# A change to a kernel

A Trainium2 kernel in raw Bass. Each change is traced through the code before it is run; then its result is given, and at the end why.

## The inputs

From the reference program:

~~~python
kernel_name = 'mk_adaln_attn_ffn_d1_seqx_r8_7fe160'
~~~

The reference program's inputs, by name, type and shape:

~~~text
x: float32 [128, 32, 512]
itok_B_0_15: int32 [128]
itok_B_8_3872: int32 [128]
L0_cond_weights: float32 [16, 32, 32]
L0_attn_Wq_c: float32 [192, 512]
L0_attn_bq_c: float32 [192]
L0_attn_Wq_up: float32 [6144, 192]
L0_attn_bq_up: float32 [6144]
L0_attn_Wkv_c: float32 [128, 512]
L0_attn_bkv_c: float32 [128]
L0_attn_Wkv_up: float32 [8192, 64]
L0_attn_bkv_up: float32 [8192]
L0_attn_Wo: float32 [512, 128]
L0_attn_bo: float32 [512]
L0_cond2_log_dt: float32 [32]
L0_cond2_C: float32 [32, 64, 2]
L0_cond2_log_A_real: float32 [32, 64]
L0_cond2_A_imag: float32 [32, 64]
L0_cond2_D: float32 [32]
L0_ffn_qweight: int32 [512, 384]
L0_ffn_weight_scale: float32 [512, 1]
L0_ffn_weight_zero_point: float32 [512, 1]
L0_ffn_bias: float32 [512]
~~~

## The kernel

This version passes the check below. Parts that the changes do not touch are left out, as marked.

~~~python
from contextlib import ExitStack
import math
import concourse.bass as bass
from concourse import mybir
F32 = mybir.dt.float32
F32R = mybir.dt.float32r
I32 = mybir.dt.int32
ALU = mybir.AluOpType
ACT = mybir.ActivationFunctionType
AX = mybir.AxisListType
P = 128
B, C, T = 128, 32, 512
NH = 32
QL, KVL, NOPE, ROPE, VH = 192, 64, 128, 64, 128
QH = NOPE + ROPE
NCOND = 16
NMODE = 64
TT = T // P
QUADS = NH // 4
NPAIR = NH // 2
SCALE = 1.0 / math.sqrt(QH)
HALF = T // 2
# ... lines 23 to 25 left out
NS = B // SB
GH = NH // 2
GP = GH // 2
NU = 2 * NS
MAGIC = 1.5 * 2.0 ** 23
# ... lines 31 to 34 left out
PI_HI = 6.28125
PI_MID = math.floor((2 * math.pi - PI_HI) * 2.0 ** 20) / 2.0 ** 20
PI_LO = 2 * math.pi - PI_HI - PI_MID
PI_IN = 3.1415925
LA, LC = 16, 32
# ... lines 40 to 50 left out
def f(ap):
    return ap.bitcast(F32)
# ... lines 53 to 56 left out
    chain(dve.scalar_tensor_tensor(out=x, in0=k, scalar=-LN2_HI, in1=x, op0=ALU.mult, op1=ALU.add))
    chain(dve.scalar_tensor_tensor(out=x, in0=k, scalar=-LN2_LO, in1=x, op0=ALU.mult, op1=ALU.add))
    chain(dve.tensor_scalar(poly, x, 1.0 / math.factorial(8), None, ALU.mult))
    for c in range(7, 3, -1):
        chain(dve.scalar_tensor_tensor(out=poly, in0=poly, scalar=1.0 / math.factorial(c), in1=x,
                                       op0=ALU.add, op1=ALU.mult))
def exp_ended(dve, chain, x, k, e2, poly):
    for c in range(3, 0, -1):
        chain(dve.scalar_tensor_tensor(out=poly, in0=poly, scalar=1.0 / math.factorial(c), in1=x,
                                       op0=ALU.add, op1=ALU.mult))
# ... lines 67 to 69 left out
    chain(dve.scalar_tensor_tensor(out=k, in0=poly, scalar=1.0, in1=two_k, op0=ALU.add, op1=ALU.mult))
    chain(dve.tensor_tensor(poly, poly, two_k, ALU.mult))
    chain(dve.scalar_tensor_tensor(out=poly, in0=two_k, scalar=-1.0, in1=poly, op0=ALU.add, op1=ALU.add))
# ... lines 73 to 75 left out
    for part in (PI_HI, PI_MID, PI_LO):
        chain(dve.scalar_tensor_tensor(out=theta, in0=k, scalar=-part, in1=theta, op0=ALU.mult, op1=ALU.add))
# ... lines 78 to 92 left out
def build(nc, d, out):
    mem = Memory(nc)
    scratch_taps = [nc.dram_tensor(f"taps_scratch{n}", (C, KROW), F32, kind="Internal").ap() for n in range(2)]
    ps = mem.ctx.enter_context(nc.psum_tensor("ps", [P, 8, 512], F32))
# ... lines 97 to 99 left out
    HC = 8
    ident = t("ident", [P, P])
    columns = t("columns", [P, 8])
    bq_c, bkv_c, bv_sum, l_pos = columns[:, 0:2], columns[:, 2:3], columns[:, 3:4], columns[:, 4:5]
    m_bias = t("m_bias", [P, NH])
    row_stat = t("row_stat", [P, 4, 2 * GP])
# ... lines 106 to 139 left out
    wvT_high = t("wvT_high", [P, NPAIR, P], F32R, at=wvT_at)
    wvT_low = t("wvT_low", [P, NPAIR, P], F32R, at=wvT_at + 8 * KB)
# ... lines 142 to 144 left out
    z_high = t("z_high", [P, 4, GP, P], F32R, at=zh_at)
    z_low = t("z_low", [P, 4, GP, P], F32R, at=zl_at)
    pT = t("pT", [P, 4, 2, GP, C], at=zl_at + 8 * KB)
    sc = t("sc", [P, 4, 2, GP, C], at=sc_at)
    pT_low = t("pT_low", [P, 4, 2, GP, C], F32R, at=sc_at)
    pT_high = t("pT_high", [P, 4, 2, GP, C], F32R, at=ph_at)
# ... lines 151 to 191 left out
    R, RX = 6, 10
    sc_last = t("sc_last", [P, 4, 2, 2, 4, C], at=wcT_at)
    pT_low_last = t("pT_low_last", [P, 4, 2, 2, 4, C], F32R, at=wcT_at)
    pT_last = t("pT_last", [P, 4, 2, 4, C], at=h_at + 4 * KB)
    pT_high_last = t("pT_high_last", [P, 4, 2, 2, 4, C], F32R, at=ph_at)
    qw = t("qw", [P, TT, 3 * P], I32, at=wcT_at)
    un = t("un", [P, P, 4], I32, at=wcT_at + 6 * KB)
    mask = t("mask", [P, TT, B], at=wcT_at + 8 * KB)
    len_i = t("len_i", [P, B], I32, at=wcT_at + 10 * KB)
    len_f = t("len_f", [P, B], at=wcT_at + 10 * KB + 512)
# ... lines 202 to 206 left out
    wfT_a = t("wfT_a", [P, TT, HALF], F32R, at=m_at)
    wfT_b = t("wfT_b", [P, TT, HALF + 2], F32R, at=m_at + 4 * KB)
    s_row = t("s_row", [P, T], at=m_at + 8 * KB + 32)
    z_row = t("z_row", [P, T], at=m_at + 32 * KB)
    c_row = t("c_row", [P, T], at=m_at + 34 * KB)
    x_s = [t(f"x_s{n}", [B, T], at=(m_at + (24 + 2 * n) * KB if n < 4 else m_at + (28 + 2 * n) * KB if n < 6 else
                                    zh_at + (2 * n - 12) * KB)) for n in range(RX)]
# ... lines 214 to 225 left out
    y_high = [t(f"y_high{n}", [P, TT, B], F32R, at=zl_at + (4 + 2 * n) * KB) for n in range(2)]
    y_low = [t(f"y_low{n}", [P, TT, B], F32R, at=qt_at + (24 + 2 * n) * KB) for n in range(2)]
    y_sum = [t(f"y_sum{n}", [B, 1], at=wcT_at + 11 * KB + 128 + 32 * n) for n in range(2)]
    res = [t(f"res{n}", [B, T], at=(qt_at + (28 + 2 * n) * KB if n < 2 else m_at + 46 * KB)) for n in range(3)]
# ... lines 230 to 233 left out
    attention_names = ("x_loaded c_loaded h_ready h_high_done h_low_done q_ready kv_ready "
                       "qca_ready q_high_done q_crossed q_done q_copied kv_done ct_ready ct_high_done ct_done t_ready qt_done s_ready s_taken "
                       "max_done sub_done exp_done sum_done inv_done norm_done turn_done ph_done pl_done z_ready "
                       "zh_done zl_done out_done o_done qt_last").split()
    taps_names = ("ssm_in step ssm_const zero_ready sin_go sin_done par_ready par_turned parT_done turn_go turn_sin "
# ... lines 239 to 245 stand in the diff
    ring_toep = [mem.sem(f"ring_toep{n}") for n in range(R)]
    stored = [mem.sem(f"stored{n}") for n in range(3)]
    BT, BS, BZ, BO, BX = 0, 2, 4, 6, 7
# ... lines 249 to 251 left out
    SBANK = (BT, BT + 1, BS, BS + 1)
# ... lines 253 to 256 left out
    LAST_SBANK = (BS, BS + 1, BZ, BZ + 1)
    LATE_ZBANK = ((BO, BX), (BS, BS + 1), (BZ, BZ + 1), (BO, BX))
# ... lines 259 to 271 stand in the diff
    th_of = lambda hs: theta[:, hs, :].rearrange("p h (x c) -> p h x c", x=4)
# ... lines 273 to 281 left out
    with nc.Block() as block:
        @block.sync
        def _(sp):
# ... lines 285 to 362 left out
            def load_x1(c):
                sp.dma_start(x_s[c % RX][:], d["x"][:, c, :]).then_inc(ring_x[c % RX], 16)
# ... lines 365 to 367 left out
                    load_x1(c)
# ... lines 369 to 380 stand in the diff
            pool.iota(l_pos[:], pattern=[[0, 1]], base=0, channel_multiplier=1,
# ... lines 382 to 447 left out
            def chain(ins):
                steps[0] += 1
                ins.then_inc(s["pool_step"], 1)
# ... lines 451 to 457 stand in the diff
            def decayed(c):
                hs = slice(HC * c, HC * c + HC)
                th, tu = th_of(hs), turns
                wide = lambda n: parT[:, n, hs].unsqueeze(2).broadcast_to([P, HC, LA])
# ... lines 462 to 478 left out
            prob_low(6, 3)
# ... lines 480 to 486 stand in the diff
                    if u == LAST - 1 and n == 0:
# ... lines 488 to 501 stand in the diff
            def with_bo(c):
                pool.wait_ge(ring_x[c % RX], 16 * (c // RX + 1))
                pool.tensor_tensor(x_s[c % RX][:], x_s[c % RX][:], bo[:], ALU.add).then_inc(s["xb_done"], 1)
# ... lines 505 to 509 left out
            for c in range(C + LAG):
                if 0 <= c < C:
# ... lines 512 to 518 stand in the diff
                        pool.wait_ge(s["f_ready"], c - 3)
                    pool.tensor_tensor(y_low[q][:], y[q][:], f(y_high[q][:]), ALU.subtract).then_inc(s["yl_done"], 1)
# ... lines 521 to 523 left out
        def _(pe):
            def three(out, lh, ll, rh, rl, start=True, stop=True):
                pe.matmul(out, lh, rh, start=start, stop=False)
                pe.matmul(out, lh, rl, start=False, stop=False)
                return pe.matmul(out, ll, rh, start=False, stop=stop)
# ... lines 529 to 543 left out
            def project_ca(k):
                if k == 0:
                    pe.wait_ge(s["wcT_done"], 2)
                for tt in range(TT):
                    if tt % 2 == 0:
                        pe.wait_ge(s["h_low_done"], 4 * k + 3 + tt // 2)
                    mm = three(ps[:, BZ + 1, :], wcT_high[:, tt, 1, :], wcT_low[:, tt, 1, :], h_high[:, :, tt, :],
                               h_low[:, :, tt, :], tt == 0, tt == TT - 1)
                mm.then_inc(s["qca_ready"], 1)
            def project_ab(k):
                for tt in range(TT):
                    mm = three(ps[:, BX, :], wcT_high[:, tt, 0, :], wcT_low[:, tt, 0, :], h_high[:, :, tt, :],
                               h_low[:, :, tt, :], tt == 0, tt == TT - 1)
                mm.then_inc(s["q_ready"], 1)
            def project_kv(k):
                if k == 0:
                    pe.wait_ge(s["wcT_done"], 3)
                for tt in range(TT):
                    mm = three(ps[:, BZ, :], wcT_high[:, tt, 2, :], wcT_low[:, tt, 2, :], h_high[:, :, tt, :],
                               h_low[:, :, tt, :], tt == 0, tt == TT - 1)
# ... lines 564 to 569 stand in the diff
            def products(g):
# ... lines 571 to 667 left out
            def scores(u, n):
                pe.wait_ge(s["qt_done"], qt_count(u + 1, 0))
                if u >= 1:
# ... lines 671 to 678 stand in the diff
                    tok = slice((4 * n + b) * C, (4 * n + b + 1) * C)
                    for half in range(2):
# ... lines 681 to 683 left out
                mm.then_inc(s["s_ready"], 1)
# ... lines 685 to 708 left out
            def values_late(n):
                if n == 0:
                    pe.wait_ge(s["c_loaded"], 128 * NS)
                    pe.wait_ge(s["o_done"], 2 * (NS - 1))
                if n == 1:
                    pe.wait_ge(s["s_taken"], 4 * LAST + 4)
                if n == 3:
                    pe.wait_ge(s["zl_done"], 8 * (LAST - 1) + 2)
                pe.wait_ge(s["pl_done"], 4 * (LAST - 1) + n + 1)
                wide = lambda tile, b: tile[:, n, b].rearrange("p a n -> p (a n)")
                value_block(LATE_ZBANK[n], n, lambda b: ((0, wide(pT_high, b)), (1, wide(pT_high, b)), (0, wide(pT_low, b))))
# ... lines 720 to 750 left out
            def output(u, n):
                k, g = u // 2, u % 2
                if n == 0:
                    pe.wait_ge(s["zl_done"], 8 * u + 8)
                    if u == 0:
                        pe.wait_ge(s["parT_done"], 1)
                    if g == 0 and k >= 1:
                        pe.wait_ge(s["o_done"], 2 * k)
                for a in (2 * n, 2 * n + 1):
                    p = GP * g + a
                    mm = three(ps[:, BO, :], wvT_high[:, p, :], wvT_low[:, p, :],
# ... lines 762 to 767 stand in the diff
                    pe.wait_ge(s["q_done"], 10)
# ... lines 769 to 774 left out
            def turned_ffn(k):
# ... lines 776 to 782 left out
# ... lines 783 to 788 stand in the diff
# ... lines 789 to 807 left out
            pe.matmul(ps[64:P, BO, 64:64 + NH], bq_raw[:, NOPE:QH], ident[0:NH, 0:NH], start=True, stop=True)
            pe.matmul(ps[:, BO, 100:101], bkv_raw[:, NOPE:NOPE + VH], ones[:], start=True,
# ... lines 810 to 821 stand in the diff
            for g in range(4):
                fold(0, 4 * g, 4 * g + 4)
# ... lines 824 to 830 left out
            for u in range(1, LAST):
# ... lines 832 to 856 left out
                else:
# ... lines 858 to 868 left out
                    if u == 8:
# ... lines 870 to 892 stand in the diff
                if c < 4:
                    pe.wait_ge(s["ol_early"], 1)
                if c == 0:
                    pe.wait_ge(s["woT_done"], 1)
                    pe.wait_ge(s["zl_done"], 8 * NU)
# ... lines 898 to 913 left out
            def convolved(c):
# ... lines 915 to 921 left out
                for e in range(TT):
                    first, last = (1, TT + 1 - e) if e < TT - 1 else (0, 2)
                    out_ = ps[:, 4 + q, (TT - last + first) * P:T]
                    rows = slice(e * P, (e + 1) * P)
                    high, low = (tile[q][:, first:last, :].rearrange("p t b -> p (t b)") for tile in (x1T_high, x1T_low))
# ... lines 927 to 935 stand in the diff
                    pe.wait_ge(s["woT_done"], 1)
                    pe.wait_ge(s["one_ready"], 1)
# ... lines 938 to 946 stand in the diff
                if 0 <= c - 1 < C:
# ... lines 948 to 955 stand in the diff
# ... lines 956 to 959 left out
            act.dma_start(bq_c[:, 0:1], col(d["L0_attn_bq_c"][0:P])).then_inc(s["bias_in"], 16)
            act.dma_start(bq_c[0:64, 1:2], col(d["L0_attn_bq_c"][P:QL])).then_inc(s["bias_in"], 16)
# ... lines 962 to 982 left out
            def projected_kv(k):
                act.wait_ge(s["kv_ready"], k + 1)
                act.activation(kv[:], ps[:, BZ, :], ACT.Identity, bias=bkv_c[:, 0:1]).then_inc(s["kv_done"], 1)
# ... lines 986 to 990 left out
            def lat_taken(g):
                act.wait_ge(s["lat_ready"], g + 1)
                if g >= 2:
                    act.wait_ge(s["fold_ready"], g - 1)
                act.copy(lat[g % 2][:], ps[:, LAT_BANK[g], 0:2 * QL + 2].rearrange("p (a c) -> p a c", a=2)[:, :, 0:QL]
                         ).then_inc(s["lat_done"], 1)
# ... lines 997 to 1007 left out
            def fold(u, j0, j1):
                if u == 0 and j0 == 0:
                    act.wait_ge(s["wcT_ready"], 3)
                    act.wait_ge(s["taps_stored"], 32)
                    act.wait_ge(s["bias_done"], 2)
                for j in range(j0, j1):
                    h = GH * (u % 2) + j
                    if j == GH - 1 and 1 <= u < LAST:
                        continue
                    if u < 2 and j % 4 == 0:
                        act.wait_ge(s["mb_done"], 2 * (h // 4) + 2)
                    act.wait_ge(s["t_ready"], GH * u + j + 1)
                    act.activation(qt[:, j, :], ps[:, FOLD_BANK[(j // 2) % 2] + j % 2, :], ACT.Identity,
# ... lines 1021 to 1032 stand in the diff
                    act.wait_ge(s["fold_ready"], QUADS)
# ... lines 1034 to 1040 left out
            def output(k, n):
                act.wait_ge(s["out_done"], 2 * k + 2)
                if k == 3:
                    act.wait_ge(s["gf_ready"], 1)
                if k == 4:
                    act.wait_ge(s["taps_ready"], 2)
                    act.wait_ge(s["taps_stored"], 64)
                first = 16 * k + 8 * n
                act.activation(o_sum[:, :, first:first + 8].rearrange("p c b -> p b c"),
                               ps[:, BO, n * HT:(n + 1) * HT].rearrange("p (b c) -> p b c", b=8), ACT.Identity,
                               bias=bv_sum[:, 0:1]).then_inc(s["o_done"], 1)
# ... lines 1052 to 1057 left out
            def wo_high():
                act.wait_ge(s["woT_ready"], 1)
                act.copy(woT_high[:], ps[:, BX, :]).then_inc(s["woT_high_done"], 1)
            act.wait_ge(s["const_ready"], 2)
            act.copy(warm[:], ones[:])
            for m_ in range(3):
                act.wait_ge(s["wcT_ready"], m_ + 1)
                act.copy(wcT_high[:, :, m_, :],
# ... lines 1066 to 1076 stand in the diff
            for g in range(4):
                fold(0, 4 * g, 4 * g + 4)
# ... lines 1079 to 1173 left out
            fold(LAST, 6, 8)
            prob(LAST - 1, 2)
# ... lines 1176 to 1200 stand in the diff
            act.activation(o_high[0][:, :, EARLY:].rearrange("p c b -> p b c"),
                           ps[:, BO, :].rearrange("p (b c) -> p b c", b=SB)[:, :, 0:4], ACT.Identity,
# ... lines 1203 to 1206 left out
            def split(g):
                if g >= 2:
                    act.wait_ge(s["a_ready"], 4 * (g - 1))
                if g == 1:
                    act.wait_ge(s["o_done"], 2 * NS)
                act.copy(o_high[g % 2][:], o_sum[:, 4 * g:4 * g + 4, :]).then_inc(s["oh_done"], 1)
            for c in range(C + LAG):
# ... lines 1214 to 1222 left out
                if 0 <= c - 2 < C:
                    q = (c - 2) % 2
                    act.wait_ge(s["y_done"], c - 1)
                    if c - 2 >= 2:
                        act.wait_ge(s["f_ready"], c - 3)
# ... lines 1228 to 1238 stand in the diff
                ins.then_inc(s["step"], 1)
                dve.wait_ge(s["step"], steps[0])
# ... lines 1241 to 1259 left out
            def latent(k):
                dve.wait_ge(s["ct_high_done"], k + 1)
                dve.tensor_tensor(ctok[:, 1, :, :].rearrange("p g c -> p (g c)"), ps[:, BZ + 1, 0:4 * KVL],
                                  f(ctok[:, 0, :, :]).rearrange("p g c -> p (g c)"), ALU.subtract).then_inc(s["ct_done"], 1)
            def weights_low(g):
                dve.wait_ge(s["fold_high"], g + 1)
                pair = lambda tile: tile[:, 2 * g:2 * g + 2].rearrange("p a c n -> p a (c n)")
                dve.tensor_tensor(pair(m_low), ps[:, TURN_BANK[g]:TURN_BANK[g] + 2, 0:3 * P], f(pair(m_high)),
# ... lines 1268 to 1294 stand in the diff
                    dve.wait_ge(s["zh_done"], 8 * u + 2 * n + e + 1)
                    part = lambda tile: tile[:, n].rearrange("p a (b e c) -> p e b a c", b=2, e=2)[:, e]
                    dve.tensor_tensor(part(z_low), ps[:, banks[e], :].rearrange("p (b a c) -> p b a c", b=2, a=GP),
                                      f(part(z_high)), ALU.subtract).then_inc(s["zl_done"], 1)
# ... lines 1299 to 1330 left out
            def angles(first, last):
                for i in range(first, last):
                    angle_step(i // 12, i % 12)
            def bias_part(g):
                dve.wait_ge(s["lat_done"], g + 1)
                for e in range(2):
                    dve.tensor_copy(m_bias[0:64, 4 * g + e:4 * g + 4:2],
                                    ps[64 * e:64 * e + 64, LAT_BANK[g], QL:2 * QL + 2:QL + 1]).then_inc(s["mb_done"], 1)
# ... lines 1339 to 1385 left out
            dve.tensor_copy(wq_nope[:, :, QL], ps[:, BO, 0:NH]).then_inc(s["bq_copied"], 1)
            dve.tensor_copy(m_bias[64:P, :], ps[64:P, BO, 64:64 + NH]).then_inc(s["bias_done"], 1)
            dve.tensor_copy(bv_sum[:], ps[:, BO, 100:101]).then_inc(s["bias_done"], 1)
            mixed_low(0)
            mixed_low(1)
# ... lines 1391 to 1400 stand in the diff
# ... lines 1401 to 1460 left out
            for n in range(1, 4):
                normalised(0, n)
            dve.wait_ge(s["par_turned"], 1)
# ... lines 1464 to 1479 stand in the diff
                    pk = qw[:].rearrange("p t (g e) -> p t g e", e=3)
                    for k in range(TT):
# ... lines 1482 to 1484 left out
                        chain(dve.tensor_scalar(un[:, :, 3], pk[:, k, :, 2], 63, None, ALU.bitwise_and))
# ... lines 1486 to 1495 stand in the diff
                for n in range(4):
                    take_scores(u, n)
                if u % 2 == 0:
# ... lines 1499 to 1505 stand in the diff
                    angles(turn[0], turn[1])
# ... lines 1507 to 1523 left out
                if u == 8:
                    taps_taken(1)
                    dve.wait_ge(s["taps_done"], 2)
                    dve.tensor_tensor(taps[0:1, :, 0], taps[0:1, :, 0], d_row[:], ALU.add).then_inc(s["taps_done"], 1)
                    dve.wait_ge(s["taps_done"], 3)
# ... lines 1529 to 1555 stand in the diff
            dve.scalar_tensor_tensor(out=o_low[0][:, :, EARLY:].rearrange("p c b -> p b c"),
# ... lines 1557 to 1559 left out
                                     op1=ALU.subtract).then_inc(s["ol_done"], 1)
            dve.wait_ge(s["c_done"], 1)
            def split(g):
                dve.wait_ge(s["oh_done"], g + 1)
                dve.tensor_tensor(o_low[g % 2][:], o_sum[:, 4 * g:4 * g + 4, :], f(o_high[g % 2][:]),
                                  ALU.subtract).then_inc(s["ol_done"], 1)
            for c in range(C + LAG):
# ... lines 1567 to 1574 left out
                                      tiles(x_s[c % RX]), ALU.add).then_inc(s["x1_done"], 1)
                if c % 4 == 1 and c // 4 + 1 < C // 4:
                    split(c // 4 + 1)
                if 0 <= c - 1 < C:
# ... lines 1579 to 1582 left out
                    dve.tensor_tensor(x1T_low[q][:, 1:, :].rearrange("p t b -> p (t b)"), ps[:, 2 + q, :],
                                      f(x1T_high[q][:, 1:, :]).rearrange("p t b -> p (t b)"),
                                      ALU.subtract).then_inc(s["x1T_done"], 1)
                if 0 <= c - 2 < C:
                    q = (c - 2) % 2
                    dve.wait_ge(s["conv_ready"], c - 1)
                    if c - 2 >= 2:
# ... lines 1590 to 1604 stand in the diff
                    dve.scalar_tensor_tensor(out=acc, in0=two(c_row), scalar=y_sum[k % 2][:, 0:1],
# ... lines 1606 to 1611 stand in the diff
         "L0_attn_bo", "L0_cond2_log_dt", "L0_cond2_C", "L0_cond2_log_A_real", "L0_cond2_A_imag", "L0_cond2_D",
# ... lines 1613 to 1626 left out
~~~

## The check

Each version is built for the chip and then run in the instruction-level simulator with its race detector on. The run must end, and the outputs must be finite and agree with the reference within bounds. A version can fail by a data race, a semaphore race, a deadlock, NaN or inf, wrong values, a read of memory that it has not written, or a refusal by the build. The simulator fills memory that was never written with NaN and refuses most reads of bytes that still belong to an earlier tile.

## Change 1, to the kernel above

~~~diff
--- before.py
+++ after.py
@@ -239,7 +239,7 @@
                   "decay_go decay_done pool_step gf_ready taps_ready taps_done taps_stored").split()
     ffn_names = "ffn_in wo_in len_in one_ready row_in wf_ready wfT_ready wfT_done c_done oh_early ol_early woT_ready woT_high_done woT_done".split()
     channel_names = ("bias2_in xb_done oh_done ol_done a_ready x1_done x1b_done b_ready x1T_zero x1T_high_done x1T_done conv_ready y_done "
-                     "yh_done yl_done f_ready f_scaled sum_taken f_rested res_done").split()
+                     "yh_done yl_done f_half res_half f_ready f_scaled sum_taken f_rested res_done").split()
     s = {n: mem.sem(n) for n in weight_names + attention_names + taps_names + ffn_names + channel_names}
     gather_in = [mem.sem(f"gather_in{n}") for n in range(2)]
     ring_x = [mem.sem(f"ring_x{n}") for n in range(RX)]
@@ -259,13 +259,10 @@
     LAST = NU - 1
     LAG = 3
     qt_count = lambda u, j: GH * u + j - max(0, min(u, LAST) - 1)
+    f_bank = lambda c: 6 if c < C - 2 else 2 if c == C - 2 else 0
     flat = lambda ap: ap.rearrange("p b a n -> p (b a n)")
-    half_of = lambda tile, u, n: tile[:, n, u - LAST].rearrange("p b a n -> p (b a n)")
-    piece_of = lambda tile, last, u, n: flat(tile[:, n]) if u < LAST else half_of(last, u, n)
-    sc_of = lambda u, n: piece_of(sc, sc_last, u, n)
-    pT_of = lambda u, n: flat(pT[:, n]) if u < LAST else pT_last[:, n].rearrange("p b a n -> p (b a n)")
-    pT_high_of = lambda u, n: piece_of(pT_high, pT_high_last, u, n)
-    pT_low_of = lambda u, n: piece_of(pT_low, pT_low_last, u, n)
+    pT_two = lambda m_: pT_last[:, 2 * m_:2 * m_ + 2].rearrange("p n b a c -> p n (b a c)")
+    two_of = lambda tile, u, m_: tile[:, 2 * m_:2 * m_ + 2, u - LAST].rearrange("p n b a c -> p n (b a c)")
     EARLY = B - SB
     by_h = lambda n, hs: parT[:, n, hs].unsqueeze(2).unsqueeze(3).broadcast_to([P, HC, 4, LA])
     by_l = lambda tile: tile[:].rearrange("p (x c) -> p x c", x=4).unsqueeze(1).broadcast_to([P, HC, 4, LA])
@@ -369,12 +366,16 @@
             sp.wait_ge(s["out_done"], NU)
             for c in range(R, RX):
                 load_x1(c)
-            for c in range(C):
+            for c in range(C - 1):
                 store(c)
                 if c + R < C:
                     load(c + R)
+            for n in range(2):
+                cols = slice(HALF * (1 - n), HALF * (2 - n))
+                sp.wait_ge(s["res_half"], n + 1)
+                sp.dma_start(out[:, C - 1, cols], res[(C - 1) % 3][:, cols]).then_inc(stored[(C - 1) % 3], 16)
             for n in range(3):
-                sp.wait_ge(stored[n], 16 * len(range(n, C, 3)))
+                sp.wait_ge(stored[n], 16 * (len(range(n, C, 3)) + (n == (C - 1) % 3)))
         @block.gpsimd
         def _(pool):
             col = lambda ap: ap.rearrange("(p a) -> p a", a=1)
@@ -451,7 +452,11 @@
                 pool.wait_ge(s["pool_step"], steps[0])
             def prob_low(u, n):
                 pool.wait_ge(s["ph_done"], 4 * u + n + 1)
-                pool.tensor_tensor(pT_low_of(u, n), pT_of(u, n), f(pT_high_of(u, n)), ALU.subtract).then_inc(s["pl_done"], 1)
+                pool.tensor_tensor(flat(pT_low[:, n]), flat(pT[:, n]), f(flat(pT_high[:, n])), ALU.subtract).then_inc(s["pl_done"], 1)
+            def prob_low_two(u, m_):
+                pool.wait_ge(s["ph_done"], 4 * u + 2 * m_ + 2)
+                pool.tensor_tensor(two_of(pT_low_last, u, m_), pT_two(m_), f(two_of(pT_high_last, u, m_)),
+                                   ALU.subtract).then_inc(s["pl_done"], 2)
             def decay(c):
                 hs = slice(HC * c, HC * c + HC)
                 pool.tensor_tensor(turns, by_h(0, hs), by_l(pos), ALU.mult).then_inc(s["decay_go"], 1)
@@ -480,7 +485,7 @@
             decayed(3)
             pool.sem_inc(s["gf_ready"], 1)
             front_ended(6)
-            for u in range(7, NU + 1):
+            for u in range(7, LAST):
                 front_begun(u)
                 for n in range(4):
                     prob_low(u, n)
@@ -488,14 +493,15 @@
                         pool.wait_ge(s["t_ready"], GH * LAST)
                         pool.memset(f(wfT_b[:, :, HALF:HALF + 2]), 1.0).then_inc(s["one_ready"], 1)
                 front_ended(u)
-                if u == LAST - 2:
-                    pool.wait_ge(s["t_ready"], GH * LAST)
-                    pool.wait_ge(s["row_in"], 32)
-                    chain(pool.tensor_scalar(c_row[:], z_row[:], 0.0, 63.0, ALU.max, ALU.min))
-                    chain(pool.tensor_scalar(c_row[:], c_row[:], MAGIC, None, ALU.add))
-                    chain(pool.tensor_scalar(c_row[:], c_row[:], MAGIC, None, ALU.subtract))
-                    chain(pool.tensor_tensor(c_row[:], c_row[:], z_row[:], ALU.subtract))
-                    pool.tensor_tensor(c_row[:], c_row[:], s_row[:], ALU.mult).then_inc(s["c_done"], 1)
+            pool.wait_ge(s["row_in"], 32)
+            chain(pool.tensor_scalar(c_row[:], z_row[:], 0.0, 63.0, ALU.max, ALU.min))
+            chain(pool.tensor_scalar(c_row[:], c_row[:], MAGIC, None, ALU.add))
+            chain(pool.tensor_scalar(c_row[:], c_row[:], MAGIC, None, ALU.subtract))
+            chain(pool.tensor_tensor(c_row[:], c_row[:], z_row[:], ALU.subtract))
+            pool.tensor_tensor(c_row[:], c_row[:], s_row[:], ALU.mult).then_inc(s["c_done"], 1)
+            for u in (LAST, NU):
+                for m_ in range(2):
+                    prob_low_two(u, m_)
             pool.wait_ge(s["oh_early"], 1)
             pool.tensor_tensor(o_low[0][:, :, 0:EARLY], o_sum[:, 0:4, 0:EARLY], f(o_high[0][:, :, 0:EARLY]),
                                ALU.subtract).then_inc(s["ol_early"], 1)
@@ -512,7 +518,7 @@
                     pool.wait_ge(s["x1_done"], c + 1)
                     pool.tensor_tensor(tiles(x_s[c % RX]), backwards(x1[c % 2]), tiles(fb),
                                        ALU.add).then_inc(s["x1b_done"], 1)
-                if 0 <= c - 2 < C:
+                if 0 <= c - 2 < C - 1:
                     q = c % 2
                     pool.wait_ge(s["yh_done"], c - 1)
                     if c - 2 >= 2:
@@ -564,6 +570,8 @@
                 mm.then_inc(s["kv_ready"], 1)
             def turn_latent(k):
                 pe.wait_ge(s["kv_done"], k + 1)
+                if k == 0:
+                    pe.wait_ge(s["fold_done"], QUADS - 2)
                 for g in range(4):
                     mm = pe.transpose(ps[:, BZ + 1, 64 * g:64 * g + 64], kv[0:64, g * P:(g + 1) * P], ident[0:64, 0:64])
                 mm.then_inc(s["ct_ready"], 1)
@@ -671,8 +679,6 @@
                     pe.wait_ge(s["qt_last"], u)
                 if n == 0:
                     pe.wait_ge(s["kv_done"], u // 2 + 1)
-                if u == 0 and n == 0:
-                    pe.wait_ge(s["fold_done"], QUADS - 2)
                 if u >= 1:
                     pe.wait_ge(s["zl_done"], 8 * (u - 1) + 3 + n)
                 for b in range(4):
@@ -762,6 +768,15 @@
                                z_high[:, :, a, :], z_low[:, :, a, :], p == 0, p == NPAIR - 1)
                 if n == 3:
                     mm.then_inc(s["out_done"], 1)
+            def output_last(half):
+                pe.wait_ge(s["zl_done"], 8 * LAST + 4 * half + 4)
+                for a in range(GP):
+                    p = GP + a
+                    part = lambda tile: tile[:, 2 * half:2 * half + 2, a, :]
+                    mm = three(ps[:, BO, HALF * half:HALF * half + HALF], wvT_high[:, p, :], wvT_low[:, p, :],
+                               part(z_high), part(z_low), False, half == 1 and a == GP - 1)
+                if half == 1:
+                    mm.then_inc(s["out_done"], 1)
             def tap_products(n):
                 pe.wait_ge(s["gf_ready"], 1)
                 if n == 0:
@@ -783,6 +798,7 @@
                 mm.then_inc(s["wfT_ready"], 1)
             def turned_wo():
                 pe.wait_ge(s["wo_in"], 16)
+                pe.wait_ge(s["zl_done"], 8 * LAST)
                 for n in range(TT):
                     mm = pe.transpose(ps[:, BX, n * P:(n + 1) * P], wo_raw[:, n, :], ident[:])
                 mm.then_inc(s["woT_ready"], 1)
@@ -810,12 +826,12 @@
                       stop=True).then_inc(s["bias_ready"], 1)
             mixed_x(0)
             mixed_x(1)
+            project_ca(0)
+            project_ab(0)
             pe.wait_ge(s["wk_in"], 16)
             products(0)
-            project_ca(0)
-            project_ab(0)
+            project_kv(0)
             turned_weights(0)
-            project_kv(0)
             products(1)
             products(2)
             turned_weights(1)
@@ -870,23 +886,23 @@
                         tap_products(1)
             for j in range(2):
                 fold(LAST, 4 * j, 4 * j + 4)
+            values_late(0)
             for n in range(4):
                 scores_half(0, n)
-            for n in range(4):
+            for n in range(1, 4):
                 values_late(n)
-            for j in range(2, 4):
-                fold(LAST, 4 * j, 4 * j + 4)
+            fold(LAST, 8, 12)
+            turned_wo()
+            fold(LAST, 12, 16)
+            output(LAST - 1, 0)
             for n in range(4):
                 scores_half(1, n)
-            output(LAST - 1, 0)
-            output(LAST - 1, 1)
-            turned_wo()
-            output(LAST - 1, 2)
-            output(LAST - 1, 3)
+            for n in range(1, 4):
+                output(LAST - 1, n)
             for n in range(4):
                 values_last(n)
-            for n in range(4):
-                output(LAST, n)
+            for half in range(2):
+                output_last(half)
             def attention_out(c):
                 q, g, j = c % 2, (c // 4) % 2, c % 4
                 pe.wait_ge(s["ol_done"], c // 4 + 1)
@@ -927,9 +943,11 @@
                     mm = three(out_, toep_high[c % R][:, rows], toep_low[c % R][:, rows], high, low, e == 0, e == TT - 1)
                 mm.then_inc(s["conv_ready"], 1)
             def projected(c):
-                q = c % 2
+                q, bank = c % 2, f_bank(c)
                 pe.wait_ge(s["yl_done"], c + 1)
-                if c >= 1:
+                if c == C - 2:
+                    pe.wait_ge(s["x1T_done"], C)
+                elif 1 <= c < C - 2:
                     pe.wait_ge(s["res_done"], c)
                 else:
                     pe.wait_ge(s["o_done"], 2 * NS)
@@ -938,9 +956,19 @@
                 for k in range(TT):
                     for part in (y_high[q], y_low[q]):
                         first, last = k == 0 and part is y_high[q], k == TT - 1 and part is y_low[q]
-                        pe.matmul(ps[:, 6, 0:HALF], part[:, k, :], wfT_a[:, k, :], start=first, stop=last)
-                        mm = pe.matmul(ps[:, 7, 0:HALF + 2], part[:, k, :], wfT_b[:, k, :], start=first, stop=last)
+                        pe.matmul(ps[:, bank, 0:HALF], part[:, k, :], wfT_a[:, k, :], start=first, stop=last)
+                        mm = pe.matmul(ps[:, bank + 1, 0:HALF + 2], part[:, k, :], wfT_b[:, k, :], start=first, stop=last)
                 mm.then_inc(s["f_ready"], 1)
+            def projected_last():
+                q, bank = (C - 1) % 2, f_bank(C - 1)
+                pe.wait_ge(s["yl_done"], C)
+                pe.wait_ge(s["x1_done"], C)
+                for n, (weights, width) in enumerate(((wfT_b, HALF + 2), (wfT_a, HALF))):
+                    for k in range(TT):
+                        for part in (y_high[q], y_low[q]):
+                            mm = pe.matmul(ps[:, bank + 1 - n, 0:width], part[:, k, :], weights[:, k, :],
+                                           start=(k == 0 and part is y_high[q]), stop=(k == TT - 1 and part is y_low[q]))
+                    mm.then_inc(s["f_half"], 1)
             for c in range(C + LAG):
                 if c < C:
                     attention_out(c)
@@ -948,8 +976,9 @@
                     turned(c - 1)
                 if 0 <= c - 2 < C:
                     convolved(c - 2)
-                if 0 <= c - 3 < C:
+                if 0 <= c - 3 < C - 1:
                     projected(c - 3)
+            projected_last()
         @block.scalar
         def _(act):
             col = lambda ap: ap.rearrange("(p a) -> p a", a=1)
@@ -1021,12 +1050,19 @@
                                    bias=m_bias[:, h:h + 1]).then_inc(s["qt_done"], 1)
             def soft(u, n):
                 act.wait_ge(s["sub_done"], 4 * u + n + 1)
-                act.activation(sc_of(u, n), sc_of(u, n), ACT.Exp, scale=SCALE).then_inc(s["exp_done"], 1)
+                act.activation(flat(sc[:, n]), flat(sc[:, n]), ACT.Exp, scale=SCALE).then_inc(s["exp_done"], 1)
+            def soft_two(u, m_):
+                act.wait_ge(s["sub_done"], 4 * u + 2 * m_ + 2)
+                act.activation(two_of(sc_last, u, m_), two_of(sc_last, u, m_), ACT.Exp,
+                               scale=SCALE).then_inc(s["exp_done"], 2)
             def prob(u, n):
                 act.wait_ge(s["turn_done"], 4 * u + n + 1)
+                act.copy(flat(pT_high[:, n]), flat(pT[:, n])).then_inc(s["ph_done"], 1)
+            def prob_two(u, m_):
+                act.wait_ge(s["turn_done"], 4 * u + 2 * m_ + 2)
                 if u == LAST:
                     act.wait_ge(s["z_ready"], 4 * LAST)
-                act.copy(pT_high_of(u, n), pT_of(u, n)).then_inc(s["ph_done"], 1)
+                act.copy(two_of(pT_high_last, u, m_), pT_two(m_)).then_inc(s["ph_done"], 2)
             def values(u, n):
                 act.wait_ge(s["z_ready"], 4 * u + n + 1)
                 if u == 0 and n == 0:
@@ -1066,11 +1102,11 @@
                          ps[:, BS + m_, :].rearrange("p (t n) -> p t n", t=TT)).then_inc(s["wcT_high_done"], 1)
             mixed_high(0)
             mixed_high(1)
-            lat_taken(0)
             projected_ca(0)
             projected_ab(0)
+            lat_taken(0)
+            projected_kv(0)
             weights_high(0)
-            projected_kv(0)
             lat_taken(1)
             lat_taken(2)
             weights_high(1)
@@ -1176,25 +1212,22 @@
             prob(LAST - 1, 3)
             values(LAST - 1, 0)
             values(LAST - 1, 1)
-            soft(LAST, 0)
-            soft(LAST, 1)
+            soft_two(LAST, 0)
             values(LAST - 1, 2)
             values(LAST - 1, 3)
-            soft(LAST, 2)
-            soft(LAST, 3)
-            fold(LAST, 8, 14)
-            prob(LAST, 0)
+            soft_two(LAST, 1)
+            fold(LAST, 8, 12)
+            wo_high()
+            fold(LAST, 12, 14)
+            prob_two(LAST, 0)
             fold(LAST, 14, 16)
-            for n in range(1, 4):
-                prob(LAST, n)
-            for n in range(4):
-                soft(NU, n)
-                if n == 1:
-                    wo_high()
+            prob_two(LAST, 1)
+            for m_ in range(2):
+                soft_two(NU, m_)
             act.wait_ge(s["s_ready"], 4 * NU + 4)
             act.copy(o_high[0][:, :, 0:EARLY], o_sum[:, 0:4, 0:EARLY]).then_inc(s["oh_early"], 1)
-            for n in range(4):
-                prob(NU, n)
+            for m_ in range(2):
+                prob_two(NU, m_)
             for n in range(4):
                 values(LAST, n)
             act.wait_ge(s["out_done"], NU)
@@ -1228,11 +1261,9 @@
                     act.copy(y_high[q][:], y[q][:]).then_inc(s["yh_done"], 1)
         @block.vector
         def _(dve):
-            rows = lambda u, n: sc_of(u, n).rearrange("p (r c) -> p r c", c=C)
-            stat = lambda u, n: row_stat[:, n, :] if u < LAST else row_stat[:, n, GP * (u - LAST):GP * (u - LAST + 1)]
-            wide = lambda u, n: stat(u, n).unsqueeze(2).broadcast_to([P, 2 * GP if u < LAST else GP, C])
-            score_piece = lambda u, n: (ps[:, SBANK[n], :] if u < LAST else
-                                        ps[:, LAST_SBANK[n], 256 * (u - LAST):256 * (u - LAST + 1)])
+            rows = lambda n: flat(sc[:, n]).rearrange("p (r c) -> p r c", c=C)
+            stat = lambda n: row_stat[:, n, :]
+            wide = lambda n: stat(n).unsqueeze(2).broadcast_to([P, 2 * GP, C])
             steps = [0]
             def chain(ins):
                 steps[0] += 1
@@ -1268,27 +1299,23 @@
                                   ALU.subtract).then_inc(s["fold_done"], 1)
             def take_scores(u, n):
                 dve.wait_ge(s["s_ready"], 4 * u + n + 1)
-                dve.transpose(sc_of(u, n), score_piece(u, n)).then_inc(s["s_taken"], 1)
+                dve.transpose(flat(sc[:, n]), ps[:, SBANK[n], :]).then_inc(s["s_taken"], 1)
             def below_max(u, n):
                 dve.wait_ge(s["s_taken"], 4 * u + n + 1)
-                dve.tensor_reduce(stat(u, n), rows(u, n), AX.X, ALU.max).then_inc(s["max_done"], 1)
+                dve.tensor_reduce(stat(n), rows(n), AX.X, ALU.max).then_inc(s["max_done"], 1)
                 dve.wait_ge(s["max_done"], 4 * u + n + 1)
-                dve.tensor_tensor(rows(u, n), rows(u, n), wide(u, n), ALU.subtract).then_inc(s["sub_done"], 1)
+                dve.tensor_tensor(rows(n), rows(n), wide(n), ALU.subtract).then_inc(s["sub_done"], 1)
             def normalised(u, n):
                 dve.wait_ge(s["exp_done"], 4 * u + n + 1)
-                dve.tensor_reduce(stat(u, n), rows(u, n), AX.X, ALU.add).then_inc(s["sum_done"], 1)
+                dve.tensor_reduce(stat(n), rows(n), AX.X, ALU.add).then_inc(s["sum_done"], 1)
                 dve.wait_ge(s["sum_done"], 4 * u + n + 1)
-                dve.reciprocal(stat(u, n), stat(u, n)).then_inc(s["inv_done"], 1)
+                dve.reciprocal(stat(n), stat(n)).then_inc(s["inv_done"], 1)
                 dve.wait_ge(s["inv_done"], 4 * u + n + 1)
-                dve.tensor_tensor(rows(u, n), rows(u, n), wide(u, n), ALU.mult).then_inc(s["norm_done"], 1)
+                dve.tensor_tensor(rows(n), rows(n), wide(n), ALU.mult).then_inc(s["norm_done"], 1)
                 dve.wait_ge(s["norm_done"], 4 * u + n + 1)
                 if n == 0 and 1 <= u < LAST:
                     dve.wait_ge(s["out_done"], u)
-                if n == 0 and u == LAST:
-                    dve.wait_ge(s["wfT_ready"], TT)
-                if u == NU:
-                    dve.wait_ge(s["pl_done"], 4 * LAST + n + 1)
-                dve.transpose(pT_of(u, n), sc_of(u, n)).then_inc(s["turn_done"], 1)
+                dve.transpose(flat(pT[:, n]), flat(sc[:, n])).then_inc(s["turn_done"], 1)
             def values(u, n):
                 banks = LATE_ZBANK[n] if u == LAST - 1 else ZBANK[n]
                 for e in range(2):
@@ -1391,10 +1418,10 @@
             dve.wait_ge(s["wcT_high_done"], 3)
             dve.tensor_tensor(wcT_low[:, :, 2, :], ps[:, BS + 2, :].rearrange("p (t n) -> p t n", t=TT),
                               f(wcT_high[:, :, 2, :]), ALU.subtract).then_inc(s["wcT_done"], 1)
-            bias_part(0)
             exp_ended(dve, chain, log_in[:], ek[:], ei[:], ep[:])
             projected_ca(0)
             projected_ab(0)
+            bias_part(0)
             weights_low(0)
             bias_part(1)
             bias_part(2)
@@ -1464,16 +1491,15 @@
             dve.tensor_copy(parT[:].rearrange("p a h -> p (a h)"), ps[:, BO, 0:4 * C]).then_inc(s["parT_done"], 1)
             for u in range(1, LAST):
                 if u == 2:
-                    angles(6, 10)
+                    angles(7, 14)
                 if u == 3:
-                    angles(10, 21)
+                    angles(14, 21)
                 if u == 4:
-                    angles(27, 31)
+                    angles(27, 34)
                 if u == 5:
-                    angles(31, 42)
+                    angles(34, 41)
                 if u == LAST - 1:
                     dve.wait_ge(s["ffn_in"], 32)
-                    dve.wait_ge(s["len_in"], 16)
                     chain(dve.tensor_scalar(zr[:], zp[:], 0.0, 63.0, ALU.max, ALU.min))
                     chain(dve.tensor_scalar(zr[:], zr[:], MAGIC, None, ALU.add))
                     chain(dve.tensor_scalar(zr[:], zr[:], MAGIC, None, ALU.subtract))
@@ -1486,10 +1512,6 @@
                         chain(dve.tensor_scalar(wf[k][:], un[:].rearrange("p g e -> p (g e)"), zr[:, k:k + 1],
                                                 None, ALU.subtract))
                         dve.sem_inc(s["wf_ready"], 1)
-                    chain(dve.tensor_copy(len_f[:], len_i[:]))
-                    for k in range(TT):
-                        chain(dve.tensor_scalar(mask[:, k, :], len_f[:], l_pos[:, 0:1], float(P * k), ALU.subtract,
-                                                ALU.is_gt))
                 last_head(u)
                 for n in range(4):
                     values(u - 1, n)
@@ -1499,7 +1521,7 @@
                     latent(u // 2)
                 i = u + 1
                 if u % 2 == 1 and i < 2 * NS:
-                    turn = {1: (0, 2, 4, 6), 3: (21, 23, 25, 27), 5: (42, 44, 46, 48)}.get(u, (0,) * 4)
+                    turn = {1: (0, 2, 5, 7), 3: (21, 23, 25, 27), 5: (41, 43, 46, 48)}.get(u, (0,) * 4)
                     if u == 1:
                         dve.wait_ge(s["parT_done"], 1)
                         dve.wait_ge(s["ssm_const"], 5)
@@ -1529,27 +1551,59 @@
                     dve.tensor_copy(taps_high, taps).then_inc(s["taps_done"], 1)
                     dve.wait_ge(s["taps_done"], 4)
                     dve.tensor_tensor(taps_low, taps, f(taps_high), ALU.subtract).then_inc(s["taps_done"], 1)
-            for n in range(4):
-                take_scores(LAST, n)
-            below_max(LAST, 0)
-            below_max(LAST, 1)
+            dve.wait_ge(s["len_in"], 16)
+            chain(dve.tensor_copy(len_f[:], len_i[:]))
+            for k in range(TT):
+                chain(dve.tensor_scalar(mask[:, k, :], len_f[:], l_pos[:, 0:1], float(P * k), ALU.subtract, ALU.is_gt))
+            def two_rows(u, m_):
+                return sc_last[:, 2 * m_:2 * m_ + 2, u - LAST].rearrange("p n b a c -> p n (b a) c")
+            def two_stat(u, m_):
+                return row_stat[:, 2 * m_:2 * m_ + 2, GP * (u - LAST):GP * (u - LAST + 1)]
+            def two_wide(u, m_):
+                return two_stat(u, m_).unsqueeze(3).broadcast_to([P, 2, GP, C])
+            def take_two(u, m_):
+                bank, col = LAST_SBANK[2 * m_], 256 * (u - LAST)
+                dve.wait_ge(s["s_ready"], 4 * u + 2 * m_ + 2)
+                dve.transpose(two_of(sc_last, u, m_), ps[:, bank:bank + 2, col:col + 256]).then_inc(s["s_taken"], 2)
+            def below_two(u, m_):
+                n = 4 * u + 2 * m_ + 2
+                dve.wait_ge(s["s_taken"], n)
+                dve.tensor_reduce(two_stat(u, m_), two_rows(u, m_), AX.X, ALU.max).then_inc(s["max_done"], 2)
+                dve.wait_ge(s["max_done"], n)
+                dve.tensor_tensor(two_rows(u, m_), two_rows(u, m_), two_wide(u, m_), ALU.subtract).then_inc(s["sub_done"], 2)
+            def normalised_two(u, m_):
+                n = 4 * u + 2 * m_ + 2
+                dve.wait_ge(s["exp_done"], n)
+                dve.tensor_reduce(two_stat(u, m_), two_rows(u, m_), AX.X, ALU.add).then_inc(s["sum_done"], 2)
+                dve.wait_ge(s["sum_done"], n)
+                dve.reciprocal(two_stat(u, m_), two_stat(u, m_)).then_inc(s["inv_done"], 2)
+                dve.wait_ge(s["inv_done"], n)
+                dve.tensor_tensor(two_rows(u, m_), two_rows(u, m_), two_wide(u, m_), ALU.mult).then_inc(s["norm_done"], 2)
+                dve.wait_ge(s["norm_done"], n)
+                if u == LAST and m_ == 0:
+                    dve.wait_ge(s["wfT_ready"], TT)
+                if u == NU:
+                    dve.wait_ge(s["pl_done"], 4 * LAST + 2 * m_ + 2)
+                dve.transpose(pT_two(m_), two_of(sc_last, u, m_)).then_inc(s["turn_done"], 2)
+            take_two(LAST, 0)
+            take_two(LAST, 1)
+            below_two(LAST, 0)
             values(LAST - 1, 0)
             values(LAST - 1, 1)
-            below_max(LAST, 2)
-            below_max(LAST, 3)
+            below_two(LAST, 1)
             values(LAST - 1, 2)
             values(LAST - 1, 3)
-            for n in range(4):
-                normalised(LAST, n)
-            for n in range(4):
-                take_scores(NU, n)
-            for n in range(4):
-                below_max(NU, n)
-            for n in range(3):
-                normalised(NU, n)
+            normalised_two(LAST, 0)
+            normalised_two(LAST, 1)
             dve.wait_ge(s["woT_high_done"], 1)
+            dve.wait_ge(s["t_ready"], GH * NU)
             dve.tensor_tensor(woT_low[:], ps[:, BX, :], f(woT_high[:]), ALU.subtract).then_inc(s["woT_done"], 1)
-            normalised(NU, 3)
+            for m_ in range(2):
+                take_two(NU, m_)
+            for m_ in range(2):
+                below_two(NU, m_)
+            for m_ in range(2):
+                normalised_two(NU, m_)
             for n in range(4):
                 values(LAST, n)
             dve.wait_ge(s["oh_done"], 1)
@@ -1590,15 +1644,20 @@
                         dve.wait_ge(s["yl_done"], c - 3)
                     dve.tensor_tensor(y[q][:], ps[:, 4 + q, :].rearrange("p (t b) -> p t b", t=TT), mask[:],
                                       ALU.mult).then_inc(s["y_done"], 1)
-                if 0 <= c - 3 < C:
+                    if c - 2 == C - 1:
+                        dve.wait_ge(s["yh_done"], C)
+                        dve.wait_ge(s["f_ready"], C - 2)
+                        dve.tensor_tensor(y_low[q][:], y[q][:], f(y_high[q][:]), ALU.subtract).then_inc(s["yl_done"], 1)
+                if 0 <= c - 3 < C - 1:
                     k = c - 3
                     dve.wait_ge(s["f_ready"], k + 1)
                     dve.wait_ge(s["x1b_done"], k + 1)
                     if k >= 3:
                         dve.wait_ge(stored[k % 3], 16 * (k // 3))
-                    dve.tensor_copy(y_sum[k % 2][:], ps[:, 7, HALF:HALF + 1]).then_inc(s["sum_taken"], 1)
+                    bank = f_bank(k)
+                    dve.tensor_copy(y_sum[k % 2][:], ps[:, bank + 1, HALF:HALF + 1]).then_inc(s["sum_taken"], 1)
                     two = lambda tile: tile[:].rearrange("b (a n) -> b a n", a=2)
-                    acc = ps[:, 6:8, 0:HALF]
+                    acc = ps[:, bank:bank + 2, 0:HALF]
                     dve.tensor_tensor(acc, acc, two(s_row), ALU.mult).then_inc(s["f_scaled"], 1)
                     dve.wait_ge(s["sum_taken"], k + 1)
                     dve.wait_ge(s["f_scaled"], k + 1)
@@ -1606,6 +1665,23 @@
                                              in1=acc, op0=ALU.mult, op1=ALU.add).then_inc(s["f_rested"], 1)
                     dve.wait_ge(s["f_rested"], k + 1)
                     dve.tensor_tensor(two(res[k % 3]), acc, two(x_s[k % RX]), ALU.add).then_inc(s["res_done"], 1)
+            k = C - 1
+            bank = f_bank(k)
+            dve.wait_ge(s["x1b_done"], C)
+            dve.wait_ge(stored[k % 3], 16 * (k // 3))
+            dve.wait_ge(s["f_half"], 1)
+            dve.tensor_copy(y_sum[k % 2][:], ps[:, bank + 1, HALF:HALF + 1]).then_inc(s["sum_taken"], 1)
+            for n in range(2):
+                cols = slice(HALF * (1 - n), HALF * (2 - n))
+                acc = ps[:, bank + 1 - n, 0:HALF]
+                dve.wait_ge(s["f_half"], n + 1)
+                dve.tensor_tensor(acc, acc, s_row[:, cols], ALU.mult).then_inc(s["f_scaled"], 1)
+                dve.wait_ge(s["sum_taken"], C)
+                dve.wait_ge(s["f_scaled"], C + n)
+                dve.scalar_tensor_tensor(out=acc, in0=c_row[:, cols], scalar=y_sum[k % 2][:, 0:1], in1=acc, op0=ALU.mult,
+                                         op1=ALU.add).then_inc(s["f_rested"], 1)
+                dve.wait_ge(s["f_rested"], C + n)
+                dve.tensor_tensor(res[k % 3][:, cols], acc, x_s[k % RX][:, cols], ALU.add).then_inc(s["res_half"], 1)
     mem.free()
 NAMES = ["x", "itok_B_0_15", "itok_B_8_3872", "L0_cond_weights", "L0_attn_Wq_c", "L0_attn_bq_c", "L0_attn_Wq_up",
          "L0_attn_bq_up", "L0_attn_Wkv_c", "L0_attn_bkv_c", "L0_attn_Wkv_up", "L0_attn_bkv_up", "L0_attn_Wo",
~~~

### Trace

1. The diff, in order.
   - Semaphores `f_half` and `res_half` are added. `f_bank` (6, then 2, then 0) and `pT_two`/`two_of` views replace the `*_of` helpers.
   - SP: the last store is split in two halves on `stored[1]`.
   - Pool: `prob_low_two`; the unit loop ends at `LAST`; `c_row` moves behind it; `y_low` stops at channel C-2.
   - PE: the `fold_done` wait moves from `scores` to `turn_latent`. `output_last` (bank BO) is new and `turned_wo` waits on `zl_done`. The start and the last units are reordered, `projected` takes `bank`, and `projected_last` is new.
   - ACT: `soft_two` and `prob_two`; `wo_high` and `projected_kv` move.
   - DVE: `take_two`, `below_two` and `normalised_two`; mask and angles move; `yl_done` gets a DVE increment; the last channel is done in halves.

2. Constants. `first = 16 * k + 8 * n` gives SB = 16, so NS = 8, NU = 16, LAST = 15, GH = 16, GP = 8, C = 32.

3. Views. `sc_last` is [P,4,2,2,4,32]. `two_rows` gives [P,2,8,32], `two_stat` [P,2,8] and `two_wide` [P,2,8,32], which agree. `pT_two` and `two_of` are both [P,2,256]. `take_two` reads banks 2:4 or 4:6 at 256 columns, matching `LAST_SBANK` = (2,3,4,5). The kernel already reads two banks at once with `ps[:, 6:8, 0:HALF]`. The DVE transpose on a two-row pattern was not used before, and the Trainium skill does not say how it walks such a pattern, so this stays a small doubt.

4. Increments by 2. Before unit 15 each count is 60. `soft_two(15,0)` waits 62, and `below_two` gives 62 in one step. Unit 16 ends at 68. `normalised_two(NU, m_)` waits `pl_done` 62 and 64, which `prob_low_two(15, m_)` supplies. The Trainium skill's overview says compute semaphores go by 1; whether 2 is refused is not decided by the printed lines.

5. Could the tail deadlock? PE `values_late(0)` waits `pl_done` 57, from Pool unit 14. `scores_half(0)` follows, and `values_late(1)` waits `s_taken` 64, which both `take_two(LAST)` calls give. DVE `values(14,0..3)` needs ACT `values(14,·)`, and each ACT `soft_two` waits only for an earlier `below_two`. `turned_wo` waits `zl_done` 120, given by `values(14,3)`. ACT `wo_high` follows fold 8..12. DVE waits `t_ready` 256, and PE fold 12..16 needs only ACT folds ahead of or beside `prob_two(LAST,0)`, whose `turn_done` 62 DVE has already issued. No cycle shows.

6. Banks in the tail. `turned_wo` writes bank 7 after `zl_done` 120, when `LATE_ZBANK[3]` = (6,7) has been read. `output(14,0)` waits the same 120. `output_last(half)` waits 124 and 128, and its columns 0:256 and 256:512 match n = 0,1 and 2,3. `start=False` continues the group that p = 0 opened over 512 columns. The placement of `woT_high` and the waits inside `scores_half` are left out.

7. Start-up. In the old order `products(0)` and `turned_weights(0)` preceded the projections, whose printed lines wait on no reader of those banks, so their banks are presumably distinct. The caller of `turn_latent(0)` and the place of DVE `latent(0)` are left out. No failure follows from printed lines.

8. Pool. `c_row` formerly waited for `t_ready` 240. The wait at u == LAST-1, n == 0 still precedes it on Pool. The bodies of `front_begun(15)` and `front_begun(16)` are left out.

9. Mask. It occupies wcT_at + 8..10 KB and `len_i` starts at 10 KB. `sc_last` occupies 0..8 KB. These are disjoint, and `qw`/`un` readers are chained before `take_two`.

10. Last channels, banks. `projected(29)` uses 6,7 and waits `res_done` 29. `projected(30)` uses 2,3 after `x1T_done` 32. `projected_last` uses 0,1 after `x1_done` 32. Convolution uses 4,5. Bank reuse closes.

11. Last store. DVE waits `stored[1]` 160, from channels 1..28, ten stores. The two halves are issued only after `res_half` 1 and 2. The final wait is 16 × (11 + 1) = 192, the full total. Closed.

12. `yl_done` now has two writers. Pool runs `if 0 <= c - 2 < C - 1`, giving increments 1..31 for channels 0..30. DVE gives one for channel 31 at its c = 33. PE waits `s["yl_done"], c + 1`: channel 30 waits 31, and `projected_last` waits 32. Question: can the DVE increment arrive before Pool's increment for channel 30?

13. DVE's waits ahead of it at c = 33: `conv_ready` 32, `yl_done` c - 3 = 30, `yh_done` 32, `f_ready` C - 2 = 30.
    - `yl_done` 30 covers Pool channels 0..29 only.
    - `f_ready` 30 is `projected(29)`, which itself waited for `yl_done` 30.
    - `conv_ready` 32 is `convolved(31)`. PE issues it before `projected(30)`, so it does not carry `yl_done` 31.
    - `yh_done` 32 is ACT's copy after `y_done` 32 and `f_ready` 30. Neither names Pool channel 30.
    - DVE's k = 29 work at c = 32 waits `x1b_done` 30, which is earlier Pool work.

14. Pool's channel 30 waits `yh_done` 31 and `f_ready` 29, then subtracts. Nothing found in step 13 holds DVE behind it. With `yl_done` at 30, either Pool's channel-30 increment or DVE's channel-31 increment raises it to 31. PE `projected(30)` waits exactly 31, then reads `y_low[0]`, which Pool may still be writing. Its other wait, `x1T_done` 32, does not concern Pool. A DVE wait at `f_ready` 31 would have ordered it, but the code has 30.

15. Is the data otherwise safe? DVE writes `y_low[1]` after `f_ready` 30, so `projected(29)` has finished reading that buffer. Only the count for `y_low[0]` is ambiguous. In the usual schedule Pool may be first, because DVE also needs `convolved(31)`; the order is then accidental, not enforced.

16. Weighing. The printed lines hold one definite fault: a wait for 31 on `yl_done` that increments of two unordered engines can meet. It exists on every schedule as a missing order, while the stale `y_low[0]` read needs an unlucky one. The lesser doubts are increments of 2, the two-row transpose and the hidden start-up calls. The forecast is a semaphore race on `yl_done`, met near the end of the channel loop.

Verdict before the run: it fails with a semaphore race (chance of passing: 17 in 100).

### Result

The version failed with a semaphore race.

~~~text
SemaphoreRace: DVE (I-11982) increments semaphore 216:yl_done from 31 to 32 and is not ordered after PE (I-8084)'s wait for it >= 31, which can be met by Pool (I-1124) (incremented it to 31) and also by this update: on hardware the wait may pass after either.
~~~

## Trying a fix

Steps 12 to 14 found this: PE (I-8084) is `projected(30)`'s wait for 31, Pool (I-1124) is channel 30's increment, and DVE (I-11982) is channel 31's, observed from 31 to 32. DVE must follow Pool's increment; waiting on `yl_done` itself supplies that directly.

~~~diff
--- before.py
+++ after.py
@@ -1648,4 +1648,5 @@
                         dve.wait_ge(s["yh_done"], C)
                         dve.wait_ge(s["f_ready"], C - 2)
+                        dve.wait_ge(s["yl_done"], C - 1)
                         dve.tensor_tensor(y_low[q][:], y[q][:], f(y_high[q][:]), ALU.subtract).then_inc(s["yl_done"], 1)
                 if 0 <= c - 3 < C - 1:
~~~

Only Pool's 31 increments can satisfy the new wait, so DVE's own comes after the one that PE's wait counted. Pool's channel 30 needs `yh_done` 31 and `f_ready` 29, both due without DVE's channel 31 subtraction, so no cycle appears. The `f_ready` 30 wait still guards `y_low[1]`. The remaining risk is a second fault that this one hid, such as the two-row transposes or the reordered start and tail. Chance of passing: 77 in 100.

The patched version passed the check.

The pass confirms that ordering DVE's increment after Pool's closes the race; it does not show the bytes on a chip, as the patched version was not run there. The patch cures the fault. It gives up only the overlap of DVE's channel 31 subtraction with Pool's for channel 30. Raising the `f_ready` wait to `C - 1`, as step 14 has it, would also do, but would hold DVE behind all of `projected(30)`.

## Why change 1 failed

The message rests on this rule: an update that could satisfy a wait which did not count it has to be ordered after that wait or after the increments that it counted. Before the change Pool alone raised `yl_done`, so its own program order gave each count one meaning. A chip could be harmed if DVE came first, since PE could read channel 28's `y_low[0]` or a half-written one (not run).

The trace in hindsight. The forecast was right, and steps 12 to 14 decided it. One statement in step 7 is false: in the old order `turned_weights(0)` came after `project_ca(0)` and `project_ab(0)` and preceded only `project_kv(0)`, while `products(0)` did precede all three. The forecast does not rest on it. Recounted: `stored[1]` 160 and 192, `f_ready` 30 and 29, `t_ready` 240 and 256 all hold.

Step 7 rested on left-out lines and on "presumably"; step 6 left `scores_half` and the place of `woT_high` open, and step 8 the `front_begun` bodies. The patched version keeps the increments of 2, the two-row transpose, the new tail order and the start-up order, so its pass settles those doubts for this check, not for a chip.

To carry over. When an increment moves to another engine, as here on the last trip of a loop, check that it is ordered after every earlier wait on that semaphore which it could satisfy, or after the increments which that wait counted; an order on the buffer's data does not by itself supply that.
